# A change to a kernel

A Trainium2 kernel in raw Bass. Each change is traced through the code before it is run; then its result is given, and at the end why.

## The inputs

From the reference program:

~~~python
kernel_name = 'mk_seq_preln_d1_jaxref_r4_6d8ef3'
~~~

The reference program's inputs, by name, type and shape:

~~~text
L0_attn_x: float32 [8, 512, 512]
L0_attn_Wq: float32 [512, 512]
L0_attn_Wk: float32 [128, 512]
L0_attn_Wv: float32 [128, 512]
L0_attn_memory: float32 [128, 128]
L0_attn_memory_norm: float32 [128, 1]
L0_attn_memory_weight: float32 [1]
L0_ffn_router_w: float32 [16, 512]
L0_ffn_e_bias: float32 [16]
L0_ffn_gate_up_proj: float32 [16, 384, 512]
L0_ffn_down_proj: float32 [16, 512, 192]
L0_ffn_shared_gate_w: float32 [192, 512]
L0_ffn_shared_up_w: float32 [192, 512]
L0_ffn_shared_down_w: float32 [512, 192]
~~~

## The kernel

This version passes the check below. Parts that the changes do not touch are left out, as marked.

~~~python
from contextlib import ExitStack
import numpy as np
import concourse.bass as bass
from concourse import mybir
ALU = mybir.AluOpType
ACT = mybir.ActivationFunctionType
F32 = mybir.dt.float32
BF16 = mybir.dt.bfloat16
U32 = mybir.dt.uint32
I32 = mybir.dt.int32
AX_X = mybir.AxisListType.X
P = 128
D = 512
DC = D // P
SEQ = 512
NQ = 4
NH = 8
DH = 16
UT = 256
EPS = 1e-5
E = 16
# ... lines 22 to 28 stand in the diff
TOK = D + E
ROWS = 6 * DH
MROWS = 2
MEM = 3
SCALE = 1.0 / float(np.sqrt(np.float32(DH)))
# ... lines 34 to 48 stand in the diff
    identb = sb("identb", [P, P], BF16)
    before = sb("before", [P, P], BF16)
# ... lines 51 to 85 stand in the diff
    rt = sb("rt", [P, 3, 2, E])
# ... lines 87 to 90 left out
    mw = sb("mw", [P, 2, K, E])
    mkb = sb("mkb", [P, 2, E], BF16)
# ... lines 93 to 103 stand in the diff
    X2 = SUM[0][0:T].rearrange("(u t p) d -> u t p d", t=2, p=P)
    s_w = sem("s_weights")
    s_ws = sem("s_shared_expert_weights")
# ... lines 107 to 119 left out
    s_proj = sem("s_proj_in_psum")
# ... lines 121 to 124 left out
    s_sig = sem("s_sigma")
# ... lines 126 to 132 stand in the diff
    s_am = sem("s_mem_read")
    s_xa = sem("s_x_added")
    s_rl = sem("s_relu_q")
    s_xmst = sem("s_xm_stored")
    s_stage = [sem(f"s_head_staged{k}") for k in range(4)]
    s_maxp = sem("s_scores_for_max")
    s_maxd = sem("s_max_taken")
# ... lines 140 to 144 left out
    s_sc = sem("s_scores")
    s_exp = sem("s_exp")
    s_vs = sem("s_vs")
    s_pv = sem("s_pv")
    s_oT = sem("s_oT")
    s_otp = sem("s_o_in_psum")
    s_rec = sem("s_o_reciprocal")
    s_o = sem("s_o")
    s_misc = sem("s_misc_free")
# ... lines 154 to 160 stand in the diff
    s_bn2 = sem("s_bn2")
    s_mv2 = sem("s_mean_var2")
    s_rst2 = sem("s_rstd2_steps")
    s_rstd2 = sem("s_rstd2")
    s_xn2 = sem("s_xn2")
    s_xn2Tp = sem("s_xn2T_in_psum")
    s_xn2T = sem("s_xn2T")
    s_lg = sem("s_logits")
# ... lines 169 to 172 left out
    s_rt2 = sem("s_slot_steps")
# ... lines 174 to 195 stand in the diff
    def schedule(of_a, of_c, b):
        tables = [(of_c(c), by) for c, by in ((b - 3, 0), (b - 2, PLACES)) if c >= 0]
        tables += [(of_a(a), by) for a, by in ((b + 2, 0), (b + 3, PLACES)) if a < NU]
        def at(place):
            for table, by in tables:
# ... lines 201 to 227 stand in the diff
        def store_xm(a):
            wait(s_xa, a + 1)
            sp.dma_start(XM[a].rearrange("t p d -> p t d"), am[:]).then_inc(s_xmst, 16)
        def load_x(a):
            rows = x.rearrange("(u t p) d -> p u t d", p=P, t=2)
            if a >= 3:
                wait(s_xa, a - 2)
            sp.dma_start(x_sb[:, a % 3], rows[:, a]).then_inc(s_x[a % 3], 16)
# ... lines 236 to 243 stand in the diff
            for to, n in ((0, 3), (3, 2), (5, 1)):
                sp.dma_start(qs[to * DH:(to + n) * DH, k], q[0:n * DH]).then_inc(s_stage[k], 16)
# ... lines 246 to 252 left out
        def load_xm(c):
            if c > 0:
                wait(s_x2, 2 * c)
            wait(s_xmst, 16 * c + 16)
            sp.dma_start(xm_sb[:], XM[c].rearrange("t p d -> p t d")).then_inc(s_xml, 16)
        def store_x2(c):
            wait(s_x2, 2 * c + 2)
# ... lines 260 to 266 stand in the diff
                    stage_head(b, k, g)
                if runs(g, 2, NG + 2):
# ... lines 269 to 274 left out
                if k == 1:
# ... lines 276 to 281 left out
                    if b >= 3:
                        store_xn2(b - 3)
# ... lines 284 to 295 stand in the diff
        sp.dma_start(iotap[:], scratch["c_iotap"]).then_inc(s_const, 16)
        sp.dma_start(rest[:, 0, 0:P], scratch["c_before"]).then_inc(s_const, 16)
# ... lines 298 to 304 left out
        sp.dma_start(eb_sb[:], e_bias.partition_broadcast(P)).then_inc(s_eb, 16)
# ... lines 306 to 317 stand in the diff
        def copy(out, in_):
            return pool.tensor_scalar(out, in_, 1.0, 0.0, ALU.mult, ALU.add)
        pool.memset(zero[:], 0.0).then_inc(s_zero, 1)
# ... lines 321 to 346 left out
        def norm(a, t):
            if a > 0:
                wait(s_xnTp, 2 * a)
            wait(s_rstd, a + 1)
# ... lines 351 to 367 stand in the diff
            wait(s_split, steps + 1)
            pool.tensor_tensor(rest[:, of], qf[:, of], parts[:, of, 0], ALU.subtract).then_inc(s_split, 1)
# ... lines 370 to 372 left out
            pool.tensor_tensor(parts[:, of, 2], rest[:, of], parts[:, of, 1], ALU.subtract).then_inc(s_parts, 1)
        def store_split(a):
            wait(s_parts, 2 * a + 2)
# ... lines 376 to 382 stand in the diff
            of = slice(2 * j, 2 * j + 2)
            pool.tensor_tensor(sig[:, of], sig[:, of], sg[:, of], ALU.subtract).then_inc(s_sig, 1)
# ... lines 385 to 401 left out
        def stage_v(b, k, g):
# ... lines 403 to 406 left out
            at = 4 * (b // 2 % 3)
            of = (b % 2) * 4 * DH + k * DH
            pool.tensor_copy(vs[:, k, :, 0:DH], v_all[:, at:at + 4, of:of + DH]).then_inc(s_vs, 1)
        def slots(c):
            wait(s_wt, c + 1)
# ... lines 412 to 434 stand in the diff
            if a >= 2:
                of[-23] = [lambda: norm(a, 0), lambda: norm(a, 1)]
# ... lines 437 to 446 stand in the diff
            for k, g in heads_of(b):
                for p in range(8):
                    if p == 1 and runs(g, 0, NG):
# ... lines 450 to 460 stand in the diff
            def xnT_out(t):
# ... lines 462 to 476 left out
            def q_out(j):
                act.wait_ge(s_proj, 4 * a + (4, 3)[j])
                act.activation(qf[:, 2 * j:2 * j + 2], ps_misc[:, :].rearrange("p (q t) -> p q t", q=2),
                               ACT.Copy).then_inc(s_qf, 1)
            def exp_q(j):
                act.wait_ge(s_qf, 3 * a + (3, 2)[j])
                if a > 0:
                    act.wait_ge(s_sig, 2 * a)
                act.activation(sg[:, 2 * j:2 * j + 2], qf[:, 2 * j:2 * j + 2], ACT.Exp).then_inc(s_eq, 1)
            def below(j):
                act.wait_ge(s_eq, 2 * a + (2, 1)[j])
                act.activation(sg[:, 2 * j:2 * j + 2], sg[:, 2 * j:2 * j + 2], ACT.Relu, bias=1.0,
                               scale=-1.0).then_inc(s_eq1, 1)
            def relu_q(j):
                if a > 0:
# ... lines 492 to 499 stand in the diff
                act.activation(xn2T[:, :, t * P:(t + 1) * P], ps_misc[:, :].rearrange("p (c t) -> p c t", c=DC),
# ... lines 501 to 506 left out
        def body(b):
# ... lines 508 to 526 left out
            for k, g in heads_of(b):
                for s in range(4):
                    for half_ in range(2):
# ... lines 530 to 543 stand in the diff
        dve.wait_ge(s_gate, 1)
        dve.tensor_scalar(gate[:, 2:3], gate[:, 1:2], 1.0, None, ALU.add).then_inc(s_gate, 1)
# ... lines 546 to 562 left out
        def gated(s, n):
            dve.wait_ge(s, n)
            dve.sem_inc(s_dvg, 1)
# ... lines 566 to 569 left out
        def of_a(a):
# ... lines 571 to 579 left out
            def a_split():
                def link(ins, n):
                    ins.then_inc(s_splitd, 1)
# ... lines 583 to 589 stand in the diff
                dve.tensor_tensor(parts[:, 0:2, 2], rest[:, 0:2], parts[:, 0:2, 1], ALU.subtract).then_inc(s_parts, 1)
# ... lines 591 to 608 left out
        def of_c(c):
            def c_stats(t):
                gated(s_x2, 2 * c + t + 1)
                stats_of(c, t, x2[:, t], stats2, mv2, s_bn2, s_mv2)
# ... lines 613 to 641 left out
            def weights():
                link(dve.tensor_tensor(rt[:, 2], mkb[:], rt[:, 1], ALU.mult), 10)
                link(dve.tensor_reduce(wk4[:, 0, :, 0:1], rt[:, 2], AX_X, ALU.add), 11)
# ... lines 645 to 651 stand in the diff
            def split_max(g, k):
                dve.wait_ge(s_maxd, 8 * g)
# ... lines 654 to 674 left out
            for k, g in heads_of(b):
                for s in range(4):
                    for half_ in range(2):
# ... lines 678 to 680 left out
                        if runs(g, 0, NG):
                            maxima(g, k, s, half_)
# ... lines 683 to 691 stand in the diff
# ... lines 692 to 696 left out
        def transposes(src, t, ready, n, done):
            pe.wait_ge(ready, n)
            for i in range(DC):
                mm = pe.transpose(ps_misc[:, i * P:(i + 1) * P], src[:, t, i * P:(i + 1) * P], identf[:])
            mm.then_inc(done, 1)
# ... lines 702 to 753 left out
# ... lines 754 to 760 stand in the diff
# ... lines 761 to 779 left out
        def body(b):
# ... lines 781 to 823 left out
            for k, g in heads_of(b):
                for s in range(4):
                    for half_ in range(2):
# ... lines 827 to 839 left out
                        at(8 * k + p)
                        if p == 2 and runs(g, 1, NG + 1):
# ... lines 842 to 850 stand in the diff
    LATE = NT - EARLY
    H0 = EARLY // 2
# ... lines 853 to 898 stand in the diff
    s_tb = sem("f_table_steps")
# ... lines 900 to 906 stand in the diff
# ... lines 907 to 924 left out
# ... lines 925 to 930 stand in the diff
            self.h, self.q, self.par = h, q, par
            known = isinstance(h, int)
# ... lines 933 to 953 left out
    def after(eng_wait, s, n):
        if not (isinstance(n, int) and n <= 0):
# ... lines 956 to 967 stand in the diff
                    sp.dma_start(xt[:, pair.slot(i), 0:D], XN2[bass.ds(pair.t[i], 1)].rearrange("o p d -> (o p) d")).then_inc(
# ... lines 969 to 984 left out
        def body(before, pair, following, later):
            if later.exists:
# ... lines 987 to 1018 stand in the diff
        def load_weights(e, i):
            pool.dma_start(wts_sb[:, bass.ds(e, 1)], wts_w[:, bass.ds(e, 1)]).then_inc(s_wr[i], 16)
# ... lines 1021 to 1047 stand in the diff
            wait(s_idx, pair.routed + 1)
# ... lines 1049 to 1054 left out
        def body(before, pair, following, later):
            if before.exists and before.kind == ROUTED:
                add_rows(before)
# ... lines 1058 to 1078 left out
                join(n - 2)
# ... lines 1080 to 1087 stand in the diff
                after(act.wait_ge, s_gu, 2 * pair.h + i - 1)
                act.activation(xT[:, i], ps_x[:, i], ACT.Copy).then_inc(s_xT, 1)
# ... lines 1090 to 1102 left out
        def store(pair):
            for i in range(2):
                act.wait_ge(s_y, 2 * pair.h + i + 1)
                act.sem_inc(s_acg, 1)
# ... lines 1107 to 1122 stand in the diff
            ins.then_inc(s_tb, 1)
            dve.wait_ge(s_tb, steps[0])
        def pads():
            step(dve.tensor_scalar(padf[:], cnt[:, 0], iotap[:, 0:1], None, ALU.add))
            step(dve.tensor_tensor(padi[:], padf[:], ebase[:], ALU.add))
        bc = [P, NR, E]
        upto = small[:, 4]
        def tiles_of_experts():
            step(dve.tensor_scalar(smi[:], cnt[:, 0], float(P - 1), None, ALU.add))
            step(dve.tensor_scalar(smi[:], smi[:], 7, None, ALU.logical_shift_right))
            step(dve.tensor_copy(small[:, 0], smi[:]))
            for i, s in enumerate((1, 2, 4, 8)):
                step(dve.tensor_copy(small[:, i + 1, 0:s], small[:, i, 0:s]))
                step(dve.tensor_tensor(small[:, i + 1, s:E], small[:, i, s:E], small[:, i, 0:E - s], ALU.add))
            step(dve.tensor_tensor(small[:, 5], upto, small[:, 0], ALU.subtract))
            step(dve.scalar_tensor_tensor(small[:, 6], small[:, 5], -float(P), ebase[:], ALU.mult, ALU.add))
        def experts_of_tiles():
            dve.wait_ge(s_tc, 16)
            step(dve.tensor_tensor(big, jrow[:, 0].unsqueeze(2).to_broadcast(bc), upto.unsqueeze(1).to_broadcast(bc), ALU.is_ge))
            step(dve.tensor_reduce(jt[:, 0], big, AX_X, ALU.add))
            step(dve.tensor_scalar(jt[:, 1], jt[:, 0], float(E - 1), None, ALU.min))
            step(dve.tensor_scalar(jt[:, 2], jt[:, 0], float(E), None, ALU.is_lt))
        def onehots():
            step(dve.tensor_tensor(onehot[:], jt[:, 1].unsqueeze(2).to_broadcast(bc), iota16[:, :].unsqueeze(1).to_broadcast(bc),
                                   ALU.is_equal))
            step(dve.tensor_tensor(big, onehot[:], small[:, 6].unsqueeze(1).to_broadcast(bc), ALU.mult))
        def tables():
            step(dve.tensor_reduce(jt[:, 3], big, AX_X, ALU.add))
            step(dve.tensor_tensor(jt[:, 3], jt[:, 3], jrow[:, 1], ALU.add))
            step(dve.tensor_tensor(jt[:, 4], jt[:, 3], jrow[:, 2], ALU.subtract))
            step(dve.tensor_tensor(jt[:, 5], jt[:, 4], jt[:, 2], ALU.mult))
            step(dve.tensor_tensor(tab[0:1, 0], jt[0:1, 5], jrow[0:1, 2], ALU.add))
            dve.tensor_copy(tab[0:1, 1], jt[0:1, 1]).then_inc(s_tab, 1)
            dve.wait_ge(s_tab, 1)
# ... lines 1157 to 1189 left out
        def late_sum(pair):
# ... lines 1191 to 1198 left out
            for i in range(2):
                dve.wait_ge(s_half, 2 * late + i + 1)
                dve.tensor_tensor(yt[:, pair.slot(i)], yt[:, pair.slot(i)], sums[:, 1, pair.t[i]], ALU.add).then_inc(s_y, 1)
# ... lines 1202 to 1226 stand in the diff
                pe.wait_ge(s_x[slot], 16 * pair.q + 16)
# ... lines 1228 to 1265 left out
        def body(before, pair, following, later):
            if is_at(pair, H0):
                pe.wait_ge(s_tab, 1)
            e_before, e = experts(before), experts(pair)
# ... lines 1270 to 1286 stand in the diff
    NU = T // UT
    def dram(name, shape, dt=F32):
        return nc.dram_tensor(name, shape, dt).ap()
    scratch = {
# ... lines 1291 to 1293 left out
        "XN2": dram("xn2_rows", [NU, 2, P, D]),
        "XS": dram("rows_by_expert", [zero_row + P, RW]),
# ... lines 1296 to 1306 stand in the diff
    nr = T // P * K + E
    j = np.arange(nr)
    jrow = np.stack([j, j * P, np.full(nr, zero_row)])
    return {
# ... lines 1311 to 1315 left out
        "c_jrow": np.tile(jrow.astype(np.float32), (P, 1, 1)),
    }
def kept(nc, ctx, T):
    def sb(name, shape, dt=F32):
# ... lines 1320 to 1326 stand in the diff
           L0_ffn_shared_up_w, L0_ffn_shared_down_w):
# ... lines 1328 to 1333 left out
    B, S, _ = x.shape
    T = B * S
    gu = np.asarray(L0_ffn_gate_up_proj)
    dn = np.asarray(L0_ffn_down_proj).transpose(0, 2, 1)
    sdn = np.asarray(L0_ffn_shared_down_w).T
# ... lines 1339 to 1362 left out
~~~

## The check

Each version is built for the chip and then run in the instruction-level simulator with its race detector on. The run must end, and the outputs must be finite and agree with the reference within bounds. A version can fail by a data race, a semaphore race, a deadlock, NaN or inf, wrong values, a read of memory that it has not written, or a refusal by the build. The simulator fills memory that was never written with NaN and refuses most reads of bytes that still belong to an earlier tile.

## Change 1, to the kernel above

~~~diff
--- before.py
+++ after.py
@@ -22,7 +22,7 @@
 K = 4
 I = 192
 IR = I - P
-EARLY = 16
+EARLY = 20
 PARTS = 3
 RW = 529
 CW = D
@@ -34,15 +34,18 @@
 def sizes(T):
     stride = T + P
     return stride, E * stride
-def attention(nc, T, io, shared, keep, scratch):
+def attention(nc, ctx, T, io, shared, keep, scratch):
     x, wq, wk, wv, memory, memory_norm, memory_weight, router_w, e_bias = io
     NU = T // UT
-    ctx = ExitStack()
+    own = ExitStack()
     def sb(name, shape, dt=F32):
         return ctx.enter_context(nc.sbuf_tensor(name, shape, dt))
+    def lent(name, shape, dt=F32):
+        return own.enter_context(nc.sbuf_tensor(name, shape, dt))
+    def lent_ps(name, shape):
+        return own.enter_context(nc.psum_tensor(name, shape, F32))
     def sem(name):
         return ctx.enter_context(nc.semaphore(name))
-    w_sb = sb("w_sb", [P, DC, D + 2 * P])
     mem_sb = sb("mem_sb", [P, P + 1])
     rw_sb = sb("rw_sb", [P, DC, E])
     eb_sb = sb("eb_sb", [P, E])
@@ -51,35 +54,16 @@
     ones = sb("ones", [P, P], BF16)
     gate = sb("gate", [P, 4])
     half = sb("half", [P, 2])
-    x_sb = sb("x_sb", [P, 3, 2, D])
-    xn = sb("xn", [P, 2, D])
-    xnT = sb("xnT", [P, DC, UT])
     stats = sb("stats", [P, 2, 6])
     mv = sb("mv", [P, 2, 2])
     rs = sb("rs", [P, 4, 2])
-    qf = sb("qf", [P, NQ + 1, UT])
-    rest = sb("rest", [P, NQ + 1, UT])
-    parts = sb("parts", [P, NQ + 1, PARTS, UT], BF16)
-    sg = sb("sg", [P, NQ, UT])
-    sig = sb("sig", [P, NQ, UT])
     rn = sb("rn", [P, 2, MEM])
-    am = sb("am", [P, 2, D])
-    v_all = sb("v_all", [P, 12, P])
-    qs = sb("qs", [P, 4, NQ, SEQ], BF16)
-    ks = sb("ks", [P, 4, SEQ], BF16)
-    vs = sb("vs", [P, 4, 4, 32])
-    prob = sb("prob", [P, 4, NQ, SEQ])
     mx = sb("mx", [P, 2, 16])
     mb = sb("mb", [P, 2, 2, 16], BF16)
     mT = sb("mT", [32, 2, P], BF16)
-    oT = sb("oT", [P, SEQ])
     rec = sb("rec", [P, 16])
-    o_all = sb("o_all", [P, 4, 16, 4, DH])
-    xm_sb = sb("xm_sb", [P, 2, D])
-    x2 = sb("x2", [P, 2, D])
-    xn2 = sb("xn2", [P, 2, RW])
+    xn2 = sb("xn2", [P, 2, 2, RW])
     tokf = sb("tokf", [P, 2])
-    xn2T = sb("xn2T", [P, DC, UT])
     stats2 = sb("stats2", [P, 2, 6])
     mv2 = sb("mv2", [P, 2, 2])
     rs2 = sb("rs2", [P, 4, 2])
@@ -93,11 +77,34 @@
     wk4 = sb("wk4", [P, 3, 2, K])
     rk = sb("rk", [P, 2, 2, E])
     slotf = sb("slotf", [P, 2, K])
-    slot_now = sb("slot_now", [P, 2, K], U32)
-    ps_max = ctx.enter_context(nc.psum_tensor("ps_max", [P, 2, 2, SEQ], F32))
-    ps_exp = ctx.enter_context(nc.psum_tensor("ps_exp", [P, 2, SEQ], F32))
-    ps_pv = ctx.enter_context(nc.psum_tensor("ps_pv", [P, SEQ], F32))
+    slot_now = sb("slot_now", [P, 2, 2, K], U32)
+    w_sb = lent("w_sb", [P, DC, D + 2 * P])
+    xnT = lent("xnT", [P, DC, UT])
+    lent("room_of_experts_2_3", [P, 2, 2048])
+    qs = lent("qs", [P, 4, NQ, SEQ], BF16)
+    prob = lent("prob", [P, 4, NQ, SEQ])
+    ks = lent("ks", [P, 4, SEQ], BF16)
+    oT = lent("oT", [P, SEQ])
+    vs = lent("vs", [P, 4, 4, 32])
+    v_all = lent("v_all", [P, 12, P])
+    lent("room_in_expert_11", [P, 512])
+    o_all = lent("o_all", [P, 4, 16, 4, DH])
+    xm_sb = lent("xm_sb", [P, 2, D])
+    x2 = lent("x2", [P, 2, D])
+    xn2T = lent("xn2T", [P, DC, UT])
+    lent("room_in_expert_15", [P, 1024])
+    x_sb = lent("x_sb", [P, 3, 2, D])
+    xn = lent("xn", [P, 2, D])
+    sg = lent("sg", [P, NQ, UT])
+    sig = lent("sig", [P, NQ, UT])
+    qf = lent("qf", [P, NQ + 1, UT])
+    rest = lent("rest", [P, NQ + 1, UT])
+    parts = lent("parts", [P, NQ + 1, PARTS, UT], BF16)
+    am = lent("am", [P, 2, D])
     ps_misc = ctx.enter_context(nc.psum_tensor("ps_misc", [P, SEQ], F32))
+    ps_max = lent_ps("ps_max", [P, 2, 2, SEQ])
+    ps_exp = lent_ps("ps_exp", [P, 2, SEQ])
+    ps_pv = lent_ps("ps_pv", [P, SEQ])
     misc_b = ps_misc[:, :].bitcast(BF16)
     identf, iota16, iotap, ebase, cnt, zero = (keep[k] for k in ("identf", "iota16", "iotap", "ebase", "cnt", "zero"))
     QK, XM, SUM, XN2, XS = (scratch[k] for k in ("QK", "XM", "SUM", "XN2", "XS"))
@@ -126,7 +133,7 @@
     s_split = sem("s_split_steps")
     s_splitd = sem("s_split_steps_dve")
     s_parts = sem("s_parts")
-    s_qk = sem("s_qk_stored")
+    s_qk = [sem(f"s_qk_stored{r}") for r in range(3)]
     s_memw = sem("s_memory_weighted")
     s_rn = sem("s_mem_norm_steps")
     s_amp = sem("s_mem_in_psum")
@@ -154,7 +161,7 @@
     s_xml = sem("s_xm_loaded")
     s_x2 = sem("s_x2")
     s_x2st = sem("s_x2_stored")
-    s_xn2st = sem("s_xn2_stored")
+    s_xn2st = [sem(f"s_xn2_stored{r}") for r in range(2)]
     s_zero = sem("s_zero_rows")
     s_clear = sem("s_sums_cleared")
     s_tok = sem("s_token_numbers")
@@ -174,22 +181,17 @@
     s_wt = sem("s_weights_of_chosen")
     s_rk = sem("s_ranks")
     s_slot = sem("s_slots")
-    s_sct = sem("s_scattered")
+    s_sct = [sem(f"s_scattered{r}") for r in range(2)]
     s_spg = sem("s_sp_gate")
     s_plg = sem("s_pool_gate")
     s_dvg = sem("s_dve_gate")
-    QK_DMAS = NH * 16
+    QK_DMAS = [16, 48, 64]
     STAGED = 9 * 16
     ROUTER = 13
     SLOTS = 7
     NB = NU
-    def phases(body, first, last):
-        first()
-        for b in range(NB + 1):
-            body(b)
-        last()
     def heads_of(b):
-        return [(k, 4 * b + k) for k in range(4)]
+        return [(k, 4 * b + k) for k in range(4 if b < NB else 3)]
     PLACES = 32
     APART_C = 12
     MEM_ROUNDS = [[(0, 0), (0, 1), (0, 2)], [(0, 3), (1, 0), (1, 1)], [(1, 2), (1, 3)]]
@@ -201,27 +203,26 @@
                 for task in table.get(place - by, []):
                     task()
         return at
-    def ends(tables):
-        for p in range(-PLACES, 5 * PLACES):
+    def ends(tables, lo, hi):
+        for n in range(2 * lo, 2 * hi):
             for table, by in tables:
-                for task in table.get(p - by, []):
+                for task in table.get(n / 2 - by, []):
                     task()
     def part(table, lo, hi):
         return {p: tasks for p, tasks in table.items() if lo <= p < hi}
     def prologue(of_a):
-        ends([(part(of_a(0), -PLACES, 22), 0), (part(of_a(1), -PLACES, 12), 28), (part(of_a(1), 13, 21), 28),
-              (part(of_a(0), 22, PLACES), 30), (part(of_a(1), 12, 13), 50), (part(of_a(1), 21, PLACES), 42),
-              (part(of_a(2), -PLACES, 0), 82)])
-    def epilogue(of_c):
-        ends([(part(of_c(NU - 2), 0, PLACES), 0), (of_c(NU - 1), APART_C)])
-    def xn2_of(c):
-        return keep["last_rows"] if c == NU - 1 else xn2
+        ends([(part(of_a(0), -PLACES, 22), 0), (part(of_a(1), -PLACES, 12), 28), (part(of_a(1), 13, 20), 28),
+              (part(of_a(0), 22, PLACES), 30), (part(of_a(1), 12, 13), 50), (part(of_a(1), 20, PLACES), 42),
+              (part(of_a(2), -PLACES, 0), 82)], -PLACES, 4 * PLACES)
+    def ending(of_c):
+        tables = [(part(of_c(NU - 3), 24, PLACES), 11), (of_c(NU - 2), PLACES), (of_c(NU - 1), PLACES + APART_C)]
+        return lambda lo, hi: ends(tables, lo, hi)
+    def qk_of(h):
+        return 0 if h == 0 else 1 if h < 4 else 2
     def runs(g, lo, hi):
         return lo <= g < hi if isinstance(g, int) else True
     NG = 4 * NB
-    block = ctx.enter_context(nc.Block())
-    @block.sync
-    def _(sp):
+    def sync(sp):
         def wait(s, n):
             sp.wait_ge(s, n)
             sp.sem_inc(s_spg, 1)
@@ -236,8 +237,8 @@
         def stage_head(b, k, g):
             if not (isinstance(g, int) and g < 4):
                 wait(s_sc, 16 * g - 48)
-            if k == 0:
-                wait(s_qk, QK_DMAS * 2 * (b // 2) + 2 * QK_DMAS)
+            n = qk_of(4 * (b % 2) + k)
+            wait(s_qk[n], QK_DMAS[n] * (2 * (b // 2) + 2))
             src = QK[bass.ds(b, 1), k]
             q = src[:, 0:NQ].rearrange("o q r t -> (o r) q t")
             kk = src[:, NQ].rearrange("o r t -> (o r) t")
@@ -260,7 +261,7 @@
             sp.dma_start(X2[c].rearrange("t p d -> p t d"), x2[:]).then_inc(s_x2st, 16)
         def store_xn2(c):
             wait(s_xn2, 2 * c + 2)
-            sp.dma_start(XN2[c].rearrange("t p d -> p t d"), xn2_of(c)[:, :, 0:D]).then_inc(s_xn2st, 16)
+            sp.dma_start(XN2[c].rearrange("t p d -> p t d"), xn2[:, c % 2, :, 0:D]).then_inc(s_xn2st[c % 2], 16)
         def body(b):
             for k, g in heads_of(b):
                 if runs(g, 0, NG):
@@ -284,12 +285,15 @@
         def first():
             load_x(1)
             load_x(2)
-        def last():
-            store_x2(NU - 2)
-            load_xm(NU - 1)
-            store_xn2(NU - 2)
-            store_x2(NU - 1)
-            store_xn2(NU - 1)
+        def chain(n):
+            if n == 0:
+                store_x2(NU - 2)
+                load_xm(NU - 1)
+            if n == 1:
+                store_xn2(NU - 2)
+                store_x2(NU - 1)
+            if n == 2:
+                store_xn2(NU - 1)
         load_x(0)
         sp.dma_start(identf[:], scratch["c_identf"]).then_inc(s_const, 16)
         sp.dma_start(iota16[:], scratch["c_iota16"]).then_inc(s_const, 16)
@@ -306,12 +310,11 @@
         sp.dma_start(ebase[:], scratch["c_ebase"]).then_inc(s_eb, 16)
         for k in ("sgu", "sdn", "sdnr"):
             sp.dma_start(keep[k][:], shared[k]).then_inc(s_ws, 16)
-        phases(body, first, last)
-        sp.wait_ge(s_ws, 48)
-        sp.wait_ge(s_x2st, 16 * NU)
-        sp.wait_ge(s_xn2st, 16 * NU)
-    @block.gpsimd
-    def _(pool):
+        first()
+        for b in range(NB + 1):
+            body(b)
+        return chain
+    def gpsimd(pool, between):
         def wait(s, n):
             pool.wait_ge(s, n)
             pool.sem_inc(s_plg, 1)
@@ -351,17 +354,18 @@
             pool.tensor_scalar(xn[:, t], x_sb[:, a % 3, t], mv[:, t, 0:1], rs[:, 3, t:t + 1], ALU.subtract,
                                ALU.mult).then_inc(s_xn, 1)
         def norm2(c, t):
-            if 0 < c < NU - 1:
-                wait(s_sct, 2 * K * 16 * c)
-                wait(s_xn2st, 16 * c)
-                wait(s_xn2Tp, 2 * c)
+            if c >= 2:
+                wait(s_sct[c % 2], 2 * K * 16 * (c // 2))
+                wait(s_xn2st[c % 2], 16 * (c // 2))
+                wait(s_xn2Tp, 2 * c - 2)
             wait(s_rstd2, c + 1)
-            pool.tensor_scalar(xn2_of(c)[:, t, 0:D], x2[:, t], mv2[:, t, 0:1], rs2[:, 3, t:t + 1], ALU.subtract,
+            pool.tensor_scalar(xn2[:, c % 2, t, 0:D], x2[:, t], mv2[:, t, 0:1], rs2[:, 3, t:t + 1], ALU.subtract,
                                ALU.mult).then_inc(s_xn2, 1)
         def split(a, chunk):
             wait(s_qf, 3 * a + 2 + chunk)
             if chunk == 0 and a > 0:
-                wait(s_qk, QK_DMAS * a)
+                for n in range(3):
+                    wait(s_qk[n], QK_DMAS[n] * a)
             steps = 3 * (a if a < 2 else 2 * a - 2 + chunk)
             of = slice(2, NQ + 1) if chunk == 0 else slice(0, 2)
             copy(parts[:, of, 0], qf[:, of]).then_inc(s_split, 1)
@@ -376,7 +380,7 @@
             for h in range(NH):
                 dst = QK[bass.ds(2 * (a // 2) + h // 4, 1), h % 4].rearrange("o q (s d) t -> (o d) (q s) t", d=DH)
                 pool.dma_start(dst[:, :, bass.ds((a % 2) * UT, UT)],
-                               parts[h * DH:(h + 1) * DH].rearrange("p q s t -> p (q s) t")).then_inc(s_qk, 16)
+                               parts[h * DH:(h + 1) * DH].rearrange("p q s t -> p (q s) t")).then_inc(s_qk[qk_of(h)], 16)
         def elu(a, j):
             wait(s_eq1, 2 * a + (2, 1)[j])
             wait(s_rl, 2 * a + (2, 1)[j])
@@ -412,23 +416,23 @@
             def link(ins, n):
                 ins.then_inc(s_rt2, 1)
                 wait(s_rt2, SLOTS * c + n)
-            pool.tensor_tensor(xn2_of(c)[:, :, CW:CW + E], rt[:, 2], wk4[:, 2, :, 0:1].to_broadcast([P, 2, E]), ALU.mult)
+            pool.tensor_tensor(xn2[:, c % 2, :, CW:CW + E], rt[:, 2], wk4[:, 2, :, 0:1].to_broadcast([P, 2, E]), ALU.mult)
             link(pool.tensor_tensor(rk[:, 1], rk[:, 0], ebase[:, :].unsqueeze(1).to_broadcast([P, 2, E]), ALU.add), 1)
             link(pool.tensor_tensor(mw[:], mk[:], rk[:, 1].unsqueeze(2).to_broadcast([P, 2, K, E]), ALU.mult), 2)
             for n, w in enumerate((8, 4, 2)):
                 link(pool.tensor_tensor(mw[:, :, :, 0:w], mw[:, :, :, 0:w], mw[:, :, :, w:2 * w], ALU.add), 3 + n)
             link(pool.tensor_tensor(slotf[:].unsqueeze(3), mw[:, :, :, 0:1], mw[:, :, :, 1:2], ALU.add), 6)
             link(pool.tensor_scalar(tokf[:], tokf[:], float(UT), None, ALU.add), 7)
-            pool.tensor_scalar(xn2_of(c)[:, :, TOK:TOK + 1].bitcast(U32), tokf[:, :].unsqueeze(2), -float(UT), None, ALU.add)
-            pool.tensor_copy((keep["last_slots"] if c == NU - 1 else slot_now)[:], slotf[:]).then_inc(s_slot, 1)
+            pool.tensor_scalar(xn2[:, c % 2, :, TOK:TOK + 1].bitcast(U32), tokf[:, :].unsqueeze(2), -float(UT), None, ALU.add)
+            pool.tensor_copy(slot_now[:, c % 2], slotf[:]).then_inc(s_slot, 1)
         def scatter(c):
             wait(s_slot, c + 1)
             wait(s_xn2, 2 * c + 2)
             for t in range(2):
                 for j in range(K):
-                    at = slot_now[:, t, j:j + 1]
-                    pool.indirect_dma_start(XS, bass.IndirectOffsetOnAxis(ap=at, axis=0), xn2_of(c)[:, t],
-                                             None).then_inc(s_sct, 16)
+                    at = slot_now[:, c % 2, t, j:j + 1]
+                    pool.indirect_dma_start(XS, bass.IndirectOffsetOnAxis(ap=at, axis=0), xn2[:, c % 2, t],
+                                             None).then_inc(s_sct[c % 2], 16)
         def of_a(a):
             of = {-24: [lambda: rstd(a, mv, rs, s_mv, s_rst, s_rstd)], 10: [lambda: split(a, 0)], 12: [lambda: elu(a, 1)],
                   18: [lambda: store_split(a)], 21: [lambda: elu(a, 0)], 31: [lambda: add_x(a)]}
@@ -437,10 +441,9 @@
                 of[16] = [lambda: split(a, 1)]
             return of
         def of_c(c):
-            of = {-10: [lambda: residual(c)], -1: [lambda: rstd(c, mv2, rs2, s_mv2, s_rst2, s_rstd2)],
-                  0: [lambda: norm2(c, 0), lambda: norm2(c, 1)], 23: [lambda: slots(c)]}
-            if c < NU - 1:
-                of[24] = [lambda: scatter(c)]
+            of = {-10: [lambda: residual(c)],
+                  0: [lambda: rstd(c, mv2, rs2, s_mv2, s_rst2, s_rstd2), lambda: norm2(c, 0), lambda: norm2(c, 1)],
+                  23: [lambda: slots(c)], 24: [lambda: scatter(c)]}
             return of
         def body(b):
             at = schedule(of_a, of_c, b)
@@ -450,11 +453,12 @@
                         stage_v(b, k, g)
                     at(8 * k + p)
         clear_sums()
-        phases(body, lambda: prologue(of_a), lambda: epilogue(of_c))
-        pool.wait_ge(s_sct, (NU - 1) * 2 * K * 16)
-        pool.wait_ge(s_clear, 16 * 3)
-    @block.scalar
-    def _(act):
+        prologue(of_a)
+        for b in range(NB + 1):
+            body(b)
+            between(b)
+        return ending(of_c)
+    def scalar(act):
         act.wait_ge(s_const, 16 * 5)
         act.activation(gate[:, 1:2], gate[:, 0:1], ACT.Exp, scale=-1.0).then_inc(s_gate, 1)
         def of_a(a):
@@ -492,8 +496,8 @@
                     act.wait_ge(s_amp, MEM * a)
                 act.activation(sig[:, 2 * j:2 * j + 2], qf[:, 2 * j:2 * j + 2], ACT.Relu).then_inc(s_rl, 1)
             return {-12: [lambda: xnT_out(0)], -11: [lambda: xnT_out(1)], -3: [v_out], 1: [k_out], 7: [lambda: q_out(1)],
-                    8: [lambda: exp_q(1)], 9: [lambda: below(1)], 12: [lambda: relu_q(1)], 15: [lambda: q_out(0)],
-                    16: [lambda: exp_q(0)], 20: [lambda: below(0)], 21: [lambda: relu_q(0)]}
+                    7.5: [lambda: exp_q(1)], 8.5: [lambda: below(1)], 12: [lambda: relu_q(1)], 15: [lambda: q_out(0)],
+                    15.5: [lambda: exp_q(0)], 16.5: [lambda: below(0)], 20: [lambda: relu_q(0)]}
         def of_c(c):
             def xn2T_out(t):
                 act.wait_ge(s_xn2Tp, 2 * c + t + 1)
@@ -530,14 +534,17 @@
                         p = 2 * s + half_
                         if runs(g, 2, NG + 2):
                             exps(g, s, (2 * half_, 2 * half_ + 1))
+                        at(8 * k + p - 0.5)
                         if p == 0 and runs(g, 3, NG + 3):
                             oT_out(g)
                         at(8 * k + p)
                         if p == 2 and runs(g, 1, NG + 1):
                             mT_out(g, k)
-        phases(body, lambda: prologue(of_a), lambda: epilogue(of_c))
-    @block.vector
-    def _(dve):
+        prologue(of_a)
+        for b in range(NB + 1):
+            body(b)
+        return ending(of_c)
+    def vector(dve):
         dve.memset(ones[:], 1.0).then_inc(s_cst, 1)
         dve.memset(ks[ROWS:ROWS + 32, :, :], 1.0).then_inc(s_cst, 1)
         dve.memset(cnt[:], 0.0).then_inc(s_cst, 1)
@@ -583,7 +590,8 @@
                     gated(s_splitd, 3 * a + n)
                 gated(s_qf, 3 * a + 3)
                 if a > 0:
-                    gated(s_qk, QK_DMAS * a)
+                    for n in range(3):
+                        gated(s_qk[n], QK_DMAS[n] * a)
                 link(dve.tensor_copy(parts[:, 0:2, 0], qf[:, 0:2]), 1)
                 link(dve.tensor_tensor(rest[:, 0:2], qf[:, 0:2], parts[:, 0:2, 0], ALU.subtract), 2)
                 link(dve.tensor_copy(parts[:, 0:2, 1], rest[:, 0:2]), 3)
@@ -645,7 +653,7 @@
                 link(dve.tensor_scalar(wk4[:, 1, :, 0:1], wk4[:, 0, :, 0:1], 1e-20, None, ALU.add), 12)
                 link(dve.reciprocal(wk4[:, 2, :, 0:1], wk4[:, 1, :, 0:1]), 13)
                 dve.sem_inc(s_wt, 1)
-            return {-4: [lambda: c_stats(0)], -3: [lambda: c_stats(1)], 12: [router], 13: [best], 14: [chosen],
+            return {-4: [lambda: c_stats(0)], 0: [lambda: c_stats(1)], 12: [router], 13: [best], 14: [chosen],
                     17: [ranks_of], 20: [weights]}
         def body(b):
             at = schedule(of_a, of_c, b)
@@ -683,9 +691,11 @@
                         if p == 3 and runs(g, 3, NG + 3):
                             o_out(g, k)
                         at(8 * k + p)
-        phases(body, lambda: prologue(of_a), lambda: epilogue(of_c))
-    @block.tensor
-    def _(pe):
+        prologue(of_a)
+        for b in range(NB + 1):
+            body(b)
+        return ending(of_c)
+    def tensor(pe):
         pe.wait_ge(s_const, 16 * 5)
         pe.wait_ge(s_cst, 5)
         last_use = []
@@ -754,7 +764,7 @@
         def of_c(c):
             def c_T(t):
                 free_misc()
-                transposes(xn2_of(c), t, s_xn2, 2 * c + t + 1, s_xn2Tp)
+                transposes(xn2[:, c % 2], t, s_xn2, 2 * c + t + 1, s_xn2Tp)
                 set_free(s_xn2T, 2 * c + t + 1)
             def c_logits():
                 if isinstance(c, int) and c == 0:
@@ -842,9 +852,21 @@
                             max_T(g, k)
                         if p == 3 and runs(g, 3, NG + 3):
                             o_T(g)
-        phases(body, lambda: prologue(of_a), lambda: epilogue(of_c))
-    ctx.close()
-def feed_forward(nc, T, io, keep, scratch, out):
+        prologue(of_a)
+        for b in range(NB + 1):
+            body(b)
+        return ending(of_c)
+    own.close()
+    done = {"xn2_stored": [(s_xn2st[r], 16 * (NU // 2)) for r in range(2)], "x2_stored": [(s_x2st, 16 * NU)],
+            "x_added": [(s_xa, NU)], "xm_stored": [(s_xmst, 16 * NU)], "logits": [(s_lg, NU)], "cleared": [(s_clear, 16 * 3)],
+            "scattered": [(s_sct[r], 2 * K * 16 * (NU // 2)) for r in range(2)], "parts": [(s_parts, 2 * NU)],
+            "relu": [(s_rl, 2 * NU)], "qk_stored": [(s_qk[n], QK_DMAS[n] * NU) for n in range(3)],
+            "projected": [(s_proj, 4 * NU)], "scores": [(s_sc, 16 * NG)], "pv": [(s_pv, 4 * NG)], "o_transposed": [(s_otp, NG)],
+            "maxima": [(s_maxd, 8 * NG)], "exp": [(s_exp, 16 * NG)], "oT": [(s_oT, NG)], "elu": [(s_sig, 2 * NU)],
+            "memory_read": [(s_amp, MEM * NU)], "shared_weights": [(s_ws, 48)], "o_added": [(s_x2, 2 * NU)],
+            "xn2_early": [(s_xn2st[r], 16 * ((NU - 1 - r) // 2)) for r in range(2)], "counted": [(s_misc, NU + 1)]}
+    return {"sync": sync, "gpsimd": gpsimd, "scalar": scalar, "vector": vector, "tensor": tensor, "done": done}
+def feed_forward(nc, ctx, T, io, keep, scratch, out, heads):
     wts_w, dnr_w = io
     NT = T // P
     NR = NT * K + E
@@ -853,46 +875,55 @@
     H1 = H0 + NR // 2
     H2 = H1 + LATE // 2
     W = DC * 2 * I + D
-    POOL_PADS = 10
+    POOL_PADS = 4
     PIECES = [[(0, slice(0, I))], [(2 * P, slice(0, P)), (I, slice(P, I))]]
-    ORDER = [t0 + 2 * n for n in range(LATE // 2) for t0 in (EARLY, 0)]
+    ORDER = []
+    for n in range(EARLY // 2):
+        late = EARLY + 2 * (n * LATE // EARLY)
+        ORDER += [t for t in (late, 2 * n) if t not in ORDER]
     ZERO_ROW = sizes(T)[1]
-    ctx = ExitStack()
+    own = ExitStack()
+    done = heads["done"]
     def sb(name, shape, dt=F32):
         return ctx.enter_context(nc.sbuf_tensor(name, shape, dt))
+    def lent(name, shape, dt=F32):
+        return own.enter_context(nc.sbuf_tensor(name, shape, dt))
     def sem(name):
         return ctx.enter_context(nc.semaphore(name))
     identf, iota16, iotap, ebase, cnt, zero = (keep[k] for k in ("identf", "iota16", "iotap", "ebase", "cnt", "zero"))
     SUM, XN2, XS = (scratch[k] for k in ("SUM", "XN2", "XS"))
-    wts_sb = sb("wts_sb", [P, E, W])
-    dnr_sb = sb("dnr_sb", [P, 2, D])
     sgu_sb, sdn_sb, sdnr_sb = (keep[k] for k in ("sgu", "sdn", "sdnr"))
-    xt = sb("xt", [P, 4, RW])
-    xT = sb("xT", [P, 2, DC, P])
-    gs = sb("gs", [P, 2, I])
-    hid = sb("hid", [P, 2 * I])
-    hT = sb("hT", [P, 3, P])
-    yt = sb("yt", [P, 4, D])
     token = sb("token", [P, 4], U32)
     idx = sb("idx", [P, 4], U32)
     wpick = sb("wpick", [P, 2, E])
     wsel = sb("wsel", [P, 2])
-    wts_flat = wts_sb[:, :, :].rearrange("p e n -> p (e n)")
-    sums = wts_flat.rearrange("p (o t d) -> p o t d", o=2, d=D)
     tab = sb("tab", [1, 2, NR], U32)
     small = sb("small", [P, 8, E])
     smi = sb("smi", [P, E], I32)
     padf = sb("padf", [P, E])
     padi = sb("padi", [P, E], U32)
-    onehot = sb("onehot", [P, NR, E])
+    wts_sb = lent("wts_sb", [P, E, W])
+    xt = lent("xt", [P, 4, RW])
+    lent("room_in_x_sb", [P, 6 * D - 4 * RW])
+    xT = lent("xT", [P, 2, DC, P])
+    yt = lent("yt", [P, 4, D])
+    gs = lent("gs", [P, 2, I])
+    hid = lent("hid", [P, 2 * I])
+    hT = lent("hT", [P, 3, P])
+    lent("room_in_qf", [P, P])
+    onehot = lent("onehot", [P, NR, E])
+    lent("room_in_parts", [P, 3200 - NR * E])
+    dnr_sb = lent("dnr_sb", [P, 2, D])
+    wts_flat = wts_sb[:, :, :].rearrange("p e n -> p (e n)")
+    sums = wts_flat.rearrange("p (o t d) -> p o t d", o=2, d=D)
     room = wts_flat[:, (E - 2) * W:(E - 2) * W + NR * (E + 9)]
     big = room[:, 0:NR * E].rearrange("p (j e) -> p j e", e=E)
     jrow = room[:, NR * E:NR * (E + 3)].rearrange("p (k j) -> p k j", k=3)
     jt = room[:, NR * (E + 3):NR * (E + 9)].rearrange("p (k j) -> p k j", k=6)
-    ps_x = ctx.enter_context(nc.psum_tensor("ps_x", [P, 2, DC, P], F32))
-    ps_gu = ctx.enter_context(nc.psum_tensor("ps_gu", [P, 2, D], F32))
-    ps_h = ctx.enter_context(nc.psum_tensor("ps_h", [P, DC, P], F32))
-    ps_y = ctx.enter_context(nc.psum_tensor("ps_y", [P, 2, D], F32))
+    ps_x = own.enter_context(nc.psum_tensor("ps_x", [P, 2, DC, P], F32))
+    ps_y = own.enter_context(nc.psum_tensor("ps_y", [P, 2, D], F32))
+    ps_gu = own.enter_context(nc.psum_tensor("ps_gu", [P, 2, D], F32))
+    ps_h = own.enter_context(nc.psum_tensor("ps_h", [P, DC, P], F32))
     s_wr = [sem(f"f_expert_weights{i}") for i in range(2)]
     s_exp = sem("f_experts_ready")
     s_tc = sem("f_table_constants")
@@ -900,7 +931,6 @@
     s_tab = sem("f_tables")
     s_pad = sem("f_pads")
     s_pad2 = sem("f_last_pads")
-    s_last = sem("f_last_rows_scattered")
     s_x = [sem(f"f_x_loaded{r}") for r in range(4)]
     s_dn = [sem(f"f_down_rest_loaded{p}") for p in range(2)]
     s_xp = sem("f_xT_in_psum")
@@ -925,6 +955,7 @@
     s_spg = sem("f_sp_gate")
     s_plg = sem("f_pool_gate")
     s_acg = sem("f_act_gate")
+    s_dvg = sem("f_dve_gate")
     SHARED, ROUTED = 0, 1
     class Pair:
         def __init__(self, h, q, par):
@@ -956,12 +987,20 @@
             eng_wait(s, n)
     def is_at(pair, h):
         return isinstance(pair.h, int) and pair.h == h
-    block = ctx.enter_context(nc.Block())
-    @block.sync
-    def _(sp):
+    CHAIN = {(0, "b"): (24, 33), (1, "a"): (33, 37), (1, "b"): (37, 41), (1, "c"): (41, 44), (2, "a"): (44, 46),
+             (2, "b"): (46, 49), (2, "c"): (49, 52), (3, "a"): (52, 53), (3, "b"): (53, 56), (3, "c"): (56, 58),
+             (4, "a"): (58, 61), (4, "b"): (61, 64), (4, "c"): (64, 72)}
+    def last_units(chain, pair, spot):
+        if isinstance(pair.h, int) and (pair.h, spot) in CHAIN:
+            chain(*CHAIN[pair.h, spot])
+    def sync(sp):
         def wait(s, n):
             sp.wait_ge(s, n)
             sp.sem_inc(s_spg, 1)
+        def all_of(*names):
+            for name in names:
+                for s, n in done[name]:
+                    wait(s, n)
         def load_x(pair):
             for i in range(2):
                 if pair.kind == SHARED:
@@ -987,32 +1026,42 @@
                 wait(s_xp, 2 * pair.h + 2)
                 if pair.kind == ROUTED:
                     wait(s_tok, pair.routed + 1)
+                if is_at(later, H1):
+                    all_of("xn2_stored")
                 if is_at(later, H0):
                     wait(s_tab, 1)
-                    wait(s_last, 16 * 2 * K)
+                    all_of("scattered")
                     wait(s_pad, 16 * (POOL_PADS + 1))
                     wait(s_pad2, 16 * (E - POOL_PADS))
                 load_x(later)
-            if is_at(pair, 0):
+            for n, h in enumerate((0, 1, 2)):
+                if is_at(pair, h):
+                    chain(n)
+            if is_at(pair, 3):
+                all_of("logits", "x2_stored", "o_added")
+                sp.dma_start(jrow, scratch["c_jrow"]).then_inc(s_tc, 16)
+            if is_at(pair, 6):
                 wait(s_tb, 2)
                 for e in range(POOL_PADS, E):
                     pad(e)
+            if is_at(following, H0):
+                all_of("xm_stored")
             if following.exists and following.kind == ROUTED:
                 after(wait, s_yp, following.h - 1)
                 load_rest(following)
             if before.exists and before.late:
                 store_out(before)
         first = [Pair(h, 0, h) for h in range(2)]
+        chain = heads["sync"](sp)
+        all_of("x_added", "xn2_early")
         load_x(first[0])
-        sp.dma_start(jrow, scratch["c_jrow"]).then_inc(s_tc, 16)
         load_x(first[1])
         pairs(sp, body)
         store_out(Pair(H2 - 1, (H2 - 1) // 2, (H2 - 1) % 2))
         for r in range(4):
             sp.wait_ge(s_lst[r], 16 * (LATE // 4))
         sp.wait_ge(s_out, 16 * (EARLY // 2))
-    @block.gpsimd
-    def _(pool):
+    def gpsimd(pool):
         def wait(s, n):
             pool.wait_ge(s, n)
             pool.sem_inc(s_plg, 1)
@@ -1021,27 +1070,48 @@
         def weights_ready(h, i):
             wait(s_wr[i], 16 * (h + 1))
             pool.sem_inc(s_exp, 1)
-        for i in range(2):
-            load_weights(i, i)
-        for t in range(2):
-            for j in range(K):
-                pool.indirect_dma_start(XS, bass.IndirectOffsetOnAxis(ap=keep["last_slots"][:, t, j:j + 1], axis=0),
-                                        keep["last_rows"][:, t], None).then_inc(s_last, 16)
-        pool.dma_start(XS[ZERO_ROW:ZERO_ROW + P], zero[:]).then_inc(s_pad, 16)
-        wait(s_tb, 2)
-        for e in range(POOL_PADS):
-            pool.indirect_dma_start(XS, bass.IndirectOffsetOnAxis(ap=padi[:, e:e + 1], axis=0), zero[:],
-                                    None).then_inc(s_pad, 16)
-        for h in range(E // 2 - 2):
-            for i in range(2):
-                weights_ready(h, i)
-                load_weights(2 * h + 2 + i, i)
+        def all_of(*names):
+            for name in names:
+                for s, n in done[name]:
+                    wait(s, n)
+        def two_more(h):
+            for i in range(2):
+                if h > 0:
+                    weights_ready(h - 1, i)
+                load_weights(2 * h + i, i)
+        def between(b):
+            if b == T // UT - 2:
+                all_of("projected")
+                two_more(0)
+            if b == T // UT - 1:
+                two_more(1)
+            if b == T // UT:
+                all_of("scores")
+                two_more(2)
+        def pads():
+            pool.dma_start(XS[ZERO_ROW:ZERO_ROW + P], zero[:]).then_inc(s_pad, 16)
+            wait(s_tb, 2)
+            for e in range(POOL_PADS):
+                pool.indirect_dma_start(XS, bass.IndirectOffsetOnAxis(ap=padi[:, e:e + 1], axis=0), zero[:],
+                                        None).then_inc(s_pad, 16)
+        chain = heads["gpsimd"](pool, between)
+        chain(24, 35)
+        all_of("pv")
+        two_more(3)
+        chain(35, 44)
+        two_more(4)
+        chain(44, 50)
+        all_of("o_transposed")
+        two_more(5)
+        chain(50, 60)
+        two_more(6)
+        chain(60, 72)
+        pads()
         wait(s_tab, 1)
-        for i in range(2):
-            weights_ready(E // 2 - 2, i)
-            load_weights(E - 2 + i, i)
+        two_more(7)
         for i in range(2):
             weights_ready(E // 2 - 1, i)
+        all_of("x2_stored", "cleared")
         for r in range(4):
             wait(s_yst[r], 16 * (H0 // 2))
         def add_rows(pair):
@@ -1080,8 +1150,7 @@
         for n in range(len(ORDER) - 2, len(ORDER)):
             wait(s_sl[n], 32)
             join(n)
-    @block.scalar
-    def _(act):
+    def scalar(act):
         def x_out(pair):
             for i in range(2):
                 act.wait_ge(s_xp, 2 * pair.h + i + 1)
@@ -1107,16 +1176,23 @@
                 act.dma_start(rows_of(SUM[1], pair.t[i]), yt[:, pair.slot(i)]).then_inc(s_yst[pair.slot(i)], 16)
         def body(before, pair, following, later):
             silu(pair)
+            last_units(chain, pair, "a")
             if following.exists:
                 x_out(following)
+            last_units(chain, pair, "b")
             if before.exists and not before.late:
                 y_out(before)
             if before.exists and before.kind == SHARED and not before.late:
                 store(before)
+            last_units(chain, pair, "c")
+        chain = heads["scalar"](act)
+        for name in ("parts", "elu", "memory_read"):
+            for s, n in done[name]:
+                act.wait_ge(s, n)
+                act.sem_inc(s_acg, 1)
         x_out(Pair(0, 0, 0))
         pairs(act, body)
-    @block.vector
-    def _(dve):
+    def vector(dve):
         steps = [0]
         def step(ins):
             steps[0] += 1
@@ -1202,25 +1278,39 @@
         def body(before, pair, following, later):
             if before.exists:
                 hT_out(before)
+            last_units(chain, pair, "a")
             if pair.kind == ROUTED:
                 weights(pair)
             hidden(pair)
+            last_units(chain, pair, "b")
             if pair.kind == ROUTED:
                 tokens(pair)
             if before.exists and before.kind == ROUTED:
                 add_at(before)
-            if isinstance(pair.h, int) and pair.h < 3:
-                (experts_of_tiles, onehots, tables)[pair.h]()
+            last_units(chain, pair, "c")
+            if is_at(pair, 5):
+                pads()
+                tiles_of_experts()
+                experts_of_tiles()
+            if is_at(pair, 6):
+                for s, n in done["qk_stored"]:
+                    dve.wait_ge(s, n)
+                    dve.sem_inc(s_dvg, 1)
+                onehots()
+            if is_at(pair, 7):
+                tables()
             if before.exists and before.late:
                 late_sum(before)
-        pads()
-        tiles_of_experts()
+        chain = heads["vector"](dve)
+        for name in ("parts", "relu"):
+            for s, n in done[name]:
+                dve.wait_ge(s, n)
+                dve.sem_inc(s_dvg, 1)
         pairs(dve, body)
         end = Pair(H2 - 1, (H2 - 1) // 2, (H2 - 1) % 2)
         hT_out(end)
         late_sum(end)
-    @block.tensor
-    def _(pe):
+    def tensor(pe):
         def transpose_x(pair):
             for i in range(2):
                 slot = pair.slot(i)
@@ -1270,17 +1360,25 @@
             gate_up(pair, 0, e[0])
             if before.exists:
                 transpose_h(before)
+            last_units(chain, pair, "a")
             gate_up(pair, 1, e[1])
+            last_units(chain, pair, "b")
             if following.exists:
                 transpose_x(following)
             if before.exists:
                 down(before, e_before)
+            last_units(chain, pair, "c")
+        chain = heads["tensor"](pe)
+        for name in ("maxima", "exp", "oT", "shared_weights"):
+            for s, n in done[name]:
+                pe.wait_ge(s, n)
         transpose_x(Pair(0, 0, 0))
         pairs(pe, body)
         end = Pair(H2 - 1, (H2 - 1) // 2, (H2 - 1) % 2)
         transpose_h(end)
         down(end, [None, None])
-    ctx.close()
+    own.close()
+    return {"sync": sync, "gpsimd": gpsimd, "scalar": scalar, "vector": vector, "tensor": tensor}
 INPUTS = ["wq", "wk", "wv", "memory", "memory_norm", "memory_weight", "router_w", "e_bias"]
 def build(nc, T, a, out):
     zero_row = sizes(T)[1]
@@ -1296,11 +1394,27 @@
     } | {k: v for k, v in a.items() if k.startswith("c_")}
     with ExitStack() as ctx:
         keep = kept(nc, ctx, T)
-        attention(nc, T, [a["x"]] + [a[k] for k in INPUTS], {k: a[k] for k in ("sgu", "sdn", "sdnr")},
-                  keep, scratch)
-        scratch["XN2"] = scratch["XN2"].rearrange("u t p d -> (u t) p d")
-        feed_forward(nc, T, [a["wts"], a["dnr"]], keep, scratch,
-                     out.rearrange("b (s p) d -> (b s) p d", p=P))
+        heads = attention(nc, ctx, T, [a["x"]] + [a[k] for k in INPUTS], {k: a[k] for k in ("sgu", "sdn", "sdnr")},
+                          keep, scratch)
+        experts = feed_forward(nc, ctx, T, [a["wts"], a["dnr"]], keep,
+                               scratch | {"XN2": scratch["XN2"].rearrange("u t p d -> (u t) p d")},
+                               out.rearrange("b (s p) d -> (b s) p d", p=P), heads)
+        block = ctx.enter_context(nc.Block())
+        @block.sync
+        def _(sp):
+            experts["sync"](sp)
+        @block.gpsimd
+        def _(pool):
+            experts["gpsimd"](pool)
+        @block.scalar
+        def _(act):
+            experts["scalar"](act)
+        @block.vector
+        def _(dve):
+            experts["vector"](dve)
+        @block.tensor
+        def _(pe):
+            experts["tensor"](pe)
 def constants(T):
     i = np.arange(P)
     stride, zero_row = sizes(T)
@@ -1320,7 +1434,6 @@
         return ctx.enter_context(nc.sbuf_tensor(name, shape, dt))
     return {"identf": sb("identf", [P, P]), "iota16": sb("iota16", [P, E]), "iotap": sb("iotap", [P, 1]),
             "ebase": sb("ebase", [P, E]), "cnt": sb("cnt", [P, 1, E]), "zero": sb("zero", [P, RW]),
-            "last_rows": sb("last_rows", [P, 2, RW]), "last_slots": sb("last_slots", [P, 2, K], U32),
             "sgu": sb("sgu_sb", [P, DC, 2 * I]), "sdn": sb("sdn_sb", [P, D]), "sdnr": sb("sdnr_sb", [P, D])}
 def kernel(L0_attn_x, L0_attn_Wq, L0_attn_Wk, L0_attn_Wv, L0_attn_memory, L0_attn_memory_norm, L0_attn_memory_weight,
            L0_ffn_router_w, L0_ffn_e_bias, L0_ffn_gate_up_proj, L0_ffn_down_proj, L0_ffn_shared_gate_w,
~~~

### Trace

1. Hunks in order.
 - `EARLY` 16 to 20.
 - `attention` keeps small tiles in `ctx`. Large ones become `lent` in `own`, freed before `feed_forward` allocates.
 - `xn2` and `slot_now` get two slots.
 - `s_qk` becomes 3 semaphores; `s_xn2st` and `s_sct` become 2 each.
 - `phases` is removed; the last body has 3 heads; `ending` runs places 24 to 72.
 - Schedule keys move: Pool rstd to 0, `c_stats(1)` to 0, ACT half places.
 - `done` lists final counts.
 - `feed_forward` lays its tiles over the lent bytes. `ORDER` and `POOL_PADS` change. `CHAIN` interleaves the last units into pairs 0 to 4, and tables move to pairs 5 to 7.
 - One Block replaces two; `last_rows`, `last_slots` and `s_last` go.

2. Layout in words per partition, with T=4096 and NT=32 (8 batches of 512).
 - Attention: w_sb 0-3072, xnT to 4096, room to 8192, qs to 12288, prob to 20480, ks to 21504, oT to 22016, vs to 22528, v_all to 24064, room to 24576, o_all to 28672, xm_sb to 29696, x2 to 30720, xn2T to 31744, room to 32768, x_sb to 35840, xn to 36864, sg and sig to 38912, qf to 40192, rest to 41472, parts to 43392, am to 44416.
 - Feed-forward: wts_sb is 16*2048 = 32768, xt plus room to 35840, xT to 36864, yt to 38912, gs/hid/hT plus room to 40192, onehot (144*16 = 2304) plus 896 to 43392, dnr_sb to 44416. The two layouts match exactly if tensors are packed without padding.

3. Space. Lent is 177664 bytes and kept tiles 13064. Attention's small tiles are about 13 KB, with xn2 8464 of it. Feed-forward's small tiles are 2024. The sum is near 206000 against about 212,800. Lines 87 to 90 are not printed, but they hold router tiles of at most about 512 bytes each. PSUM: misc 1 + max 4 + exp 2 + pv 1 = 8 banks; second part ps_x 2, ps_y 2, ps_gu 2, ps_h 1 on the freed seven. Both fit.

4. PSUM reuse. ps_x and ps_y lie on ps_max, ps_gu on ps_exp, ps_h on ps_pv. PE waits for "maxima", "exp" and "oT" before `transpose_x(Pair(0, 0, 0))`, so the readers of those banks have finished. ps_misc stays separate.

5. Is each expert load after the last reader?
 - Experts 0,1 cover w_sb and xnT: `all_of("projected")` at b=14 waits for 64, and a=15 projects in b=13.
 - 2,3 are room.
 - 4,5 cover qs: "scores".
 - 6 to 9 cover prob: "pv".
 - 10,11 cover ks, oT, vs, v_all: "o_transposed", with pv and scores before it. v_all's Pool copy fed vs and so PE.
 - 12,13 cover o_all: read by `residual(15)` at 34. `rstd` at 44 waits on DVE statistics of that x2, and `two_more(6)` comes after `chain(50, 60)`.
 - 14,15: `wait(s_tab, 1)`.

6. Other overlays.
 - xt over x_sb: "x_added"; norm and statistics precede it.
 - xT over xn: `x_out` waits for PE's s_xp, and PE completes matmuls in program order, as the Trainium skill's TensorE page states.
 - yt over sg/sig: ACT waits "elu", "memory_read".
 - gs/hid/hT over qf: "parts", and DVE also "relu".
 - onehot over rest/parts: "qk_stored" at pair 6.
 - dnr_sb over am: "xm_stored" at following H0.
 - jrow at 30976-31408 lies in xn2T: SP waits "logits", "x2_stored", "o_added". DVE writes `big` only after s_tc.

7. Double buffers. `norm2(c)` for c=2 waits s_sct[0] >= 128 and s_xn2st[0] >= 16, and s_xn2Tp >= 2, which is unit 0. For c=15: s_sct[1] >= 896, seven scatters (1 to 13), and scatter(13) sits at 24+11 = 35, before norm2(15) at 44. `slots` writes the same slot afterwards. Closed.

8. s_qk counts. Per unit the DMAs are 1, 3 and 4, so 16, 48 and 64. parts has one buffer and `split` waits for all three before rewriting, so no later unit's increment can fill an earlier wait. Row b, head k uses `qk_of(4 * (b % 2) + k)`, which matches the destination `h // 4, h % 4`.

9. Does dropping k=3 in b=16 lose tasks? g=67 fails `runs(g, 3, 67)`. Places from 24 go to `ending`: c=14 has residual at 22, done in the body, stats at 28 and 32, norm at 32. c=15 has residual 34, norm 44, scatter 68. The CHAIN intervals join from 24 to 72 without a gap, and Pool's do too. Half keys such as 15.5 are met by `at(8 * k + p - 0.5)` and by `n / 2` in `ends`.

10. Deadlock question: residual(15) needs `load_xm(15)`, issued by SP at pair 0 after s_xp >= 2. PE reaches transpose 0 once attention's body finishes, without Pool's chain. SP pair 1 stores xn2(14), produced at 32. SP pair 3 waits for logits(15) with x of pair 5 already issued, while PE needs only pair 4 then. Pool's pads wait s_tb at DVE pair 5, whose x is loaded. SP pair 8 waits for s_tab, made at DVE pair 7. No cycle.

11. EARLY=20: LATE=12, H0=10, H1=82, H2=88. ORDER becomes 20,0,2,22,4,6,24,8,26,10,12,28,14,16,30,18: 16 entries, all distinct, 32 tiles. s_yst waits 16*5 (ten pairs over four slots), s_lst 16*3, s_out 16*10. The body of `join` is partly unprinted, so any assumption there of strict alternation cannot be read.

12. DRAM. Early pairs read units 0 to 9; "xn2_early" covers 0 to 13. Late pairs read to 15 behind `is_at(later, H1)`. Routed loads wait "scattered", pads 16*5 and 16*12. Could ACT's early stores to SUM[1] meet `clear_sums`, with the block boundary gone? The clear's ranges are in unprinted lines. Early rows of SUM[1] are written outright and need no clearing; rows are accumulated only behind Pool's waits for "x2_stored", "cleared" and `s_yst`.

13. "counted" is listed but never waited on. DVE's `pads()` reads cnt at pair 5. The unit's `weights` links 10 to 13 in (4, "c") come after `ranks_of` and lead into the step waits, so a final cnt update on DVE is covered. Its writer is not printed.

14. Semaphores of both parts now live together; the printed and implied count is under the 256 on the core, of which some are reserved.

15. Weighing: no certain fault appears. The riskiest new accesses are the expert loads over live attention tiles, closed by the `all_of` waits of step 5. Remaining doubts are unprinted `clear_sums`, `join`, and possible alignment padding after xt. The forecast is a pass.

Verdict before the run: it passes the check (chance of passing: 72 in 100).

### Result

The version failed with a data race.

~~~text
RaceCondition: Single-core race (core 0)
WRITE(wts_sb) without proper synchronization with prior op READ(qs) which is PE instruction #4224, but this WRITE is only synchronized with PE instructions through #4210. The current op is SDMA packets on SWDGE queue 0 (qPoolDynamic) engines 0,1,2,3,4,5,6,7,8,9,10,11,12,13,14,15 (#238 on engine 0).
Prior Instruction I-19884 :  PE Matmult wait:S[s_exp]>=971 out=[dt.float32@ps_exp_set:[[1024, 128], [1, 512]]] in=[dt.bfloat16@qs_set:[[8192, 98], [1, 512]], dt.bfloat16@ks_set+384:[[2048, 98], [1, 128]]] start_tensor_calc=True stop_tensor_calc=True tile_size=(128, 128) tile_position=(0, 0)  update:S[s_scores]++1
Current Instruction I-5083 :  PL DMACopy out=[dt.float32@wts_sb_set+6144:[[32768, 128], [1, 2048]]] in=[dt.float32@in_wts_set+6144:[[32768, 128], [1, 2048]]] queue=qPoolDynamic mode=Copy oob_is_err=True cce_op=AluOpType.bypass single_packet=False ant_dge_precooked=False  update:S[f_expert_weights1]+=16
~~~

## Trying a fix

The message names a Pool load into `wts_sb` at element 6144, expert 3, and a PE read of `qs` that it does not wait for. Step 2 places expert 3 on words 6144 to 8192, just below `qs`, but it compares sizes and not starts. After attention's `own.close()`, `feed_forward` first allocates `token` to `padi` with `sb`, 506 words, on the freed bytes where `w_sb` began. `wts_sb` therefore starts at least 506 words above `w_sb`, and expert 3 ends inside `qs`. `two_more(1)` has no wait for "scores", because expert 3 was meant to lie in the unused room. Every later overlay is shifted too, and `token` to `padi` lie on `w_sb`. The repair here is to make the starts equal. Allocating the nine small tiles after `dnr_sb`, from the same stack, does so whatever their padding, whereas extra waits would leave the overlays shifted.

~~~diff
--- before.py
+++ after.py
@@ -894,13 +894,4 @@
     SUM, XN2, XS = (scratch[k] for k in ("SUM", "XN2", "XS"))
     sgu_sb, sdn_sb, sdnr_sb = (keep[k] for k in ("sgu", "sdn", "sdnr"))
-    token = sb("token", [P, 4], U32)
-    idx = sb("idx", [P, 4], U32)
-    wpick = sb("wpick", [P, 2, E])
-    wsel = sb("wsel", [P, 2])
-    tab = sb("tab", [1, 2, NR], U32)
-    small = sb("small", [P, 8, E])
-    smi = sb("smi", [P, E], I32)
-    padf = sb("padf", [P, E])
-    padi = sb("padi", [P, E], U32)
     wts_sb = lent("wts_sb", [P, E, W])
     xt = lent("xt", [P, 4, RW])
@@ -915,4 +906,13 @@
     lent("room_in_parts", [P, 3200 - NR * E])
     dnr_sb = lent("dnr_sb", [P, 2, D])
+    token = lent("token", [P, 4], U32)
+    idx = lent("idx", [P, 4], U32)
+    wpick = lent("wpick", [P, 2, E])
+    wsel = lent("wsel", [P, 2])
+    tab = lent("tab", [1, 2, NR], U32)
+    small = lent("small", [P, 8, E])
+    smi = lent("smi", [P, E], I32)
+    padf = lent("padf", [P, E])
+    padi = lent("padi", [P, E], U32)
     wts_flat = wts_sb[:, :, :].rearrange("p e n -> p (e n)")
     sums = wts_flat.rearrange("p (o t d) -> p o t d", o=2, d=D)
~~~

`wts_sb` then starts where `w_sb` did, so expert 3 ends at word 8192 and the waits of steps 5 and 6 guard the tiles they were written for. The small tiles lie past `am`, on bytes that attention leaves unused, and the space total stays the same. Padding after `xt` would move `xT` and `yt` by a few words, still behind ACT's waits. The main risk is a second race or a wrong wait in the new interleaving that this message hid. Chance of passing: 80 in 100.

The patched version passed the check.

The run confirms the cause: with `wts_sb` starting where `w_sb` did, no race is left in the simulator; the patched version was not run on a chip. The patch cures the fault. It adds no wait and gives up no overlap and no part of the change. The room tiles and the order of the small tiles were not tested separately.

## Why change 1 failed

The rule that decides the case is in the code: a wait guards bytes and not names, so the waits before the `two_more` calls guard the tiles they were written for only if `wts_sb` starts where `w_sb` did. The allocation order sets that address. Before the change, `attention` had its own Block, in which SP waited for its last stores, and closed it before `feed_forward` opened another, so no expert load could meet a live attention tile, wherever it lay.

A chip could be harmed: the Trainium skill's architecture page calls unsynced access to the same memory a real hazard, and weights landing early would replace queries (not run).

The trace in hindsight. Step 2 went wrong: "The two layouts match exactly if tensors are packed without padding." It started both layouts at word 0. Step 3 even had the missing figure, "Feed-forward's small tiles are 2024", but used it only for the space total.

Step 5's "2,3 are room" is false in the failing version. The same shift spoils other pairings in steps 5 and 6: expert 5 reaches `prob` behind "scores" alone, expert 13 reaches `xm_sb`, and `jrow` is not at 30976-31408. Whether each of those would race was not run. In the patched version the pairings of steps 5 and 6 hold.

Step 15 looked for padding "after xt", while the shift comes before `wts_sb`. Its claim that the expert loads are "closed by the `all_of` waits of step 5" is false too: expert 3 has no such wait for `qs`. The arithmetic in steps 4, 7 and 11 stands on recount.

To carry over. When a second phase's tiles are laid over a first phase's freed ones and the waits assume which tile covers which, list every allocation between the free and the first overlaid tile, and add their bytes to each later address.
